# Attention step order, and the second layernorm split off from the down projection and deferred in the plan

A Trainium2 kernel in raw Bass, reviewed for correctness before it was run.

## The reference

~~~python
import numpy as np
import jax
import jax.numpy as jnp
def _softmax(x, axis=-1):
    return jax.nn.softmax(x, axis=axis)
def _gelu(x):
    return jax.nn.gelu(x, approximate=True)
def _silu(x):
    return jax.nn.silu(x)
def _sigmoid(x):
    return jax.nn.sigmoid(x)
def _layernorm(x, axis=-1, eps=1e-05):
    m = jnp.mean(x, axis=axis, keepdims=True)
    v = jnp.var(x, axis=axis, keepdims=True)
    return (x - m) / jnp.sqrt(v + eps)
def _scatter_add(tgt, idx, src, axis=0):
    return tgt.at[idx].add(src)
def _segment_sum(src, seg, n):
    return jax.ops.segment_sum(src, seg, n)
kernel_name = 'mk_seq_postln_d1_jaxref_r4_7abe9d'
def setup_inputs(seed: int=0):
    np.random.seed(seed)
    _w = jnp.asarray
    def _L0_attn_setup():
        import math
        import jax, jax.numpy as jnp
        import numpy as np
        B, T, D_MODEL, N_HEADS = (2, 512, 256, 16)
        HEAD_DIM = D_MODEL // N_HEADS
        def _alibi_slopes(n_heads: int) -> np.ndarray:
            def pow2(n):
                start = 2.0 ** (-(8.0 / n))
                return [start * start ** i for i in range(n)]
            if math.log2(n_heads).is_integer():
                s = pow2(n_heads)
            else:
                cp = 2 ** math.floor(math.log2(n_heads))
                base = pow2(cp)
                extra = pow2(2 * cp)[1::2]
                s = base + extra[:n_heads - cp]
            return np.asarray(s, dtype=np.float32)
        SLOPES = jnp.asarray(_alibi_slopes(N_HEADS))
        key = jax.random.key(seed)
        k1, k2, k3 = jax.random.split(key, 3)
        x = jax.random.normal(k1, (B, T, D_MODEL), dtype=jnp.float32)
        Wqkv = jax.random.normal(k2, (D_MODEL, 3 * D_MODEL), dtype=jnp.float32) * 0.02
        Wout = jax.random.normal(k3, (D_MODEL, D_MODEL), dtype=jnp.float32) * 0.02
        return {'x': x, 'Wqkv': Wqkv, 'Wout': Wout}
    _L0_attn_in = _L0_attn_setup()
    def _L0_ffn_setup():
        import jax, jax.numpy as jnp
        import numpy as np
        DIM = 256
        HIDDEN = 768
        SCALE = 1.0 / 127.0
        def _dequant(w_int, dtype):
            return w_int.astype(dtype) * jnp.asarray(SCALE, dtype)
        key = jax.random.key(seed)
        k_x, k_g, k_u, k_d = jax.random.split(key, 4)
        x = jax.random.normal(k_x, (4, 512, DIM), dtype=jnp.float32)
        w_gate = jax.random.randint(k_g, (HIDDEN, DIM), -127, 128, dtype=jnp.int32)
        w_up = jax.random.randint(k_u, (HIDDEN, DIM), -127, 128, dtype=jnp.int32)
        w_down = jax.random.randint(k_d, (DIM, HIDDEN), -127, 128, dtype=jnp.int32)
        return {'x': x, 'w_gate': w_gate, 'w_up': w_up, 'w_down': w_down}
    _L0_ffn_in = _L0_ffn_setup()
    _d = {'L0_attn_x': _L0_attn_in['x'], 'L0_attn_Wqkv': _L0_attn_in['Wqkv'], 'L0_attn_Wout': _L0_attn_in['Wout'], 'L0_ffn_w_gate': _L0_ffn_in['w_gate'], 'L0_ffn_w_up': _L0_ffn_in['w_up'], 'L0_ffn_w_down': _L0_ffn_in['w_down']}
    _x0 = _d['L0_attn_x']
    _d['L0_attn_x'] = jax.random.normal(jax.random.fold_in(jax.random.key(seed), 1), (32, 512, 256), dtype=_x0.dtype)
    del _x0
    return _d
def reference(L0_attn_x, L0_attn_Wqkv, L0_attn_Wout, L0_ffn_w_gate, L0_ffn_w_up, L0_ffn_w_down):
    def _L0_attn_ref(x, Wqkv, Wout):
        import math
        import jax, jax.numpy as jnp
        import numpy as np
        B, T, D_MODEL, N_HEADS = (2, 512, 256, 16)
        HEAD_DIM = D_MODEL // N_HEADS
        def _alibi_slopes(n_heads: int) -> np.ndarray:
            def pow2(n):
                start = 2.0 ** (-(8.0 / n))
                return [start * start ** i for i in range(n)]
            if math.log2(n_heads).is_integer():
                s = pow2(n_heads)
            else:
                cp = 2 ** math.floor(math.log2(n_heads))
                base = pow2(cp)
                extra = pow2(2 * cp)[1::2]
                s = base + extra[:n_heads - cp]
            return np.asarray(s, dtype=np.float32)
        SLOPES = jnp.asarray(_alibi_slopes(N_HEADS))
        Bc, Tc, Dc = x.shape
        qkv = x @ Wqkv
        q, k, v = jnp.split(qkv, 3, axis=-1)
        q = q.reshape(Bc, Tc, N_HEADS, HEAD_DIM)
        k = k.reshape(Bc, Tc, N_HEADS, HEAD_DIM)
        v = v.reshape(Bc, Tc, N_HEADS, HEAD_DIM)
        scale = 1.0 / math.sqrt(HEAD_DIM)
        logits = jnp.einsum('bihd,bjhd->bhij', q, k) * scale
        pos = jnp.arange(Tc, dtype=jnp.float32)
        rel = pos[None, :] - pos[:, None]
        logits = logits + SLOPES[None, :, None, None] * rel[None, None, :, :]
        causal = pos[:, None] >= pos[None, :]
        logits = jnp.where(causal[None, None, :, :], logits, -jnp.inf)
        attn = jax.nn.softmax(logits, axis=-1)
        out = jnp.einsum('bhij,bjhd->bihd', attn, v).reshape(Bc, Tc, Dc)
        return out @ Wout
    def _L0_ffn_ref(x, w_gate, w_up, w_down):
        import jax, jax.numpy as jnp
        import numpy as np
        DIM = 256
        HIDDEN = 768
        SCALE = 1.0 / 127.0
        def _dequant(w_int, dtype):
            return w_int.astype(dtype) * jnp.asarray(SCALE, dtype)
        wg = _dequant(w_gate, x.dtype)
        wu = _dequant(w_up, x.dtype)
        wd = _dequant(w_down, x.dtype)
        gate = jnp.einsum('bsd,hd->bsh', x, wg)
        up = jnp.einsum('bsd,hd->bsh', x, wu)
        h = jax.nn.silu(gate) * up
        return jnp.einsum('bsh,dh->bsd', h, wd)
    x = L0_attn_x
    x = _layernorm(x + _L0_attn_ref(x, L0_attn_Wqkv, L0_attn_Wout), axis=-1)
    x = _layernorm(x + _L0_ffn_ref(x, L0_ffn_w_gate, L0_ffn_w_up, L0_ffn_w_down), axis=-1)
    return x
_drawn_inputs = setup_inputs
def setup_inputs(seed=0):
    import zlib
    import numpy as np
    out = dict(_drawn_inputs(seed))
    spreads = {}
    factors = {}
    for name, (base, spread) in spreads.items():
        noise = np.random.default_rng([zlib.crc32(name.encode()), seed]).standard_normal(out[name].shape)
        drawn = base * np.exp(spread * noise) if base else spread * noise
        out[name] = jnp.asarray(drawn.astype(out[name].dtype))
    for name, factor in factors.items():
        out[name] = (out[name] * factor).astype(out[name].dtype)
    return out
~~~

## The kernel before

This version passed the check below.

Parts that the change does not touch are left out, as marked.

~~~python
from contextlib import ExitStack
import numpy as np
import concourse.bass as bass
from concourse import mybir
F32 = mybir.dt.float32
F32R = mybir.dt.float32r
BF16 = mybir.dt.bfloat16
I32 = mybir.dt.int32
ALU = mybir.AluOpType
ACT = mybir.ActivationFunctionType
AX = mybir.AxisListType
P = 128
HALF = P // 2
HEADS, HEAD_DIM = 16, 16
UNIT_HEADS = P // HEAD_DIM
UNIT_PAIRS = UNIT_HEADS // 2
GROUP = 4
BANK, BANKS = 512, 8
TILES = 5
EDGE_ROWS = HALF // 4
ALIBI_ROWS, COARSE_ROWS = 4, 10
MAX_LO_ROW, MAX_HI_ROW = HALF - 5, HALF - 1
PASS1_ROWS = MAX_HI_ROW
MASKED = -1.5e38
COARSELY_MASKED = -2.0 ** 100
EPS = 1e-5
W_SCALE = float(np.float32(1.0 / 127.0))
QB2_PARTS, QB0, QB1, QB3, QB2 = 0, 3, 4, 5, 6
MAX_PLANES = 7
PV_PARTS = ((0, 1), (1, 4))
S, F, V = "scores", "first", "pv"
NORM_BEHIND = 4
ATTENTION = ((S, 0), (F, 0), (S, 1), (F, 1), (S, 2), (F, 2), (V, -2, 1, 0), (S, 3), (F, 3), (F, 4), (S, 4), (V, -2, 1, 1),
             (F, 5), (S, 5), (F, 6), (S, 6), (F, 7), (V, -1, 0, 0), (V, -1, 0, 1), (S, 7), (F, 8), (S, 8), (F, 9), (S, 9))
H_BUFFERS = 4
def alibi_slopes():
    start = 2.0 ** (-(8.0 / HEADS))
    return np.asarray([start * start ** i for i in range(HEADS)], dtype=np.float32)
def constants(tokens, scale):
    slopes = alibi_slopes() / np.float32(scale)
    slope_hi = (slopes.view(np.uint32) & np.uint32(0xFFFFF000)).view(np.float32)
    slope_lo = slopes - slope_hi
    position = np.arange(tokens, dtype=np.float32) - tokens // 2
    ones = np.ones(tokens, np.float32)
    rows = np.zeros((2, 2, 2, EDGE_ROWS, UNIT_PAIRS, tokens), np.float32)
    stretch = np.arange(tokens) // -(-tokens // COARSE_ROWS)
    for h in range(HEADS):
        q, k = (rows[h // UNIT_HEADS, side, h % 2, :, h % UNIT_HEADS // 2] for side in range(2))
        q[0], k[0] = slope_hi[h] * ones, position
        q[1], k[1] = slope_lo[h] * ones, position
        q[2], k[2] = position, -slope_hi[h] * ones
        q[3], k[3] = position, -slope_lo[h] * ones
        for s in range(COARSE_ROWS):
            q[ALIBI_ROWS + s] = stretch == s
            k[ALIBI_ROWS + s] = np.where(stretch > s, np.float32(COARSELY_MASKED), np.float32(0))
        k[EDGE_ROWS - 2] = k[EDGE_ROWS - 1] = -ones
    identity = np.eye(P, dtype=np.float32)
    stair = np.where(np.arange(HALF)[None, :] > np.arange(HALF)[:, None], np.float32(MASKED), np.float32(0)).astype(np.float32)
    stair[HALF - 1] = MASKED
    turned = np.zeros((2, HALF, P), np.float32)
    turned[0, :, :HALF] = turned[1, :, :HALF] = turned[1, :, HALF:] = np.eye(HALF)
    turned[:, HALF - 1, :] = 0
    turned[1, HALF - 1, :HALF] = 1
    planes = [turned[0], turned[1], np.concatenate([stair, stair], 1)]
    return rows, np.stack([identity] + [np.concatenate([table, table]) for table in planes], 1)
class Plan:
    def __init__(self, batches):
        self.batches, self.units = batches, 2 * batches
        self.order, self.norms_due = [], []
        self.banks, self.before = {}, {}
        self.user, self.used = [None] * BANKS, list(range(-BANKS, 0))
        for w in range(-2, self.units + 5):
            self.attention(w)
            self.rest(w)
        self.norms()
    def add(self, *step):
        self.order.append(step)
    def occupy(self, step, banks):
        self.banks[step] = banks
        self.before[step] = list(dict.fromkeys(self.user[i] for i in banks if self.user[i] is not None))
        for i in banks:
            self.user[i], self.used[i] = step, len(self.order)
        self.add(*step)
    def resume(self, step, earlier):
        self.banks[step] = self.banks[earlier]
        for i in self.banks[step]:
            self.user[i], self.used[i] = step, len(self.order)
        self.add(*step)
    def norms(self):
        for step in self.norms_due:
            self.add(*step)
        self.norms_due = []
    def take(self, *step):
        self.occupy(step, [min(range(BANKS), key=lambda i: self.used[i])])
    def by_age(self, pairs):
        return sorted(pairs, key=lambda i: max(self.used[2 * i:2 * i + 2]))
    def has(self, u):
        return 0 <= u < self.units
    def attention(self, w):
        pairs = self.by_age(range(BANKS // 2))
        score_pairs, first_pairs = [pairs[0], pairs[2]], [pairs[1], pairs[3]]
        held = None
        for what, k, *rest in ATTENTION:
            if what == F and self.has(w):
                pair = first_pairs[k % 2]
                self.occupy(("first", w, k), [2 * pair, 2 * pair + 1])
                self.add("row_max", w, k)
            elif what == S and self.has(w - 1):
                pair = next(p for p in self.by_age(score_pairs) if p != held)
                self.occupy(("scores", w - 1, k), [2 * pair, 2 * pair + 1])
                self.add("exp", w - 1, k)
                self.add("select", w - 1, k)
                if k == NORM_BEHIND:
                    self.norms()
            elif what == V and self.has(w + k):
                u, (g, part) = w + k, rest
                if part == 0:
                    held = self.by_age(score_pairs)[0]
                    self.occupy(("pv", u, g, 0), [2 * held])
                else:
                    self.resume(("pv", u, g, 1), ("pv", u, g, 0))
                    self.add("pv_copy", u, g)
                    self.add("send", u, g)
                    if g == 1:
                        self.add("fetch", u)
                    held = None
        self.norms()
        if self.has(w):
            self.add("combine", w)
    def split(self, *step):
        self.take(*step)
        self.add("split_hi", *step)
        self.add("split_lo", *step)
    def transposed(self, what, n):
        for c in range(2):
            self.split(what, n, c)
    def project(self, u, side):
        if self.has(u):
            self.split("project", u, side)
            if side == 1:
                self.add("spread", u)
    def values(self, b, t0):
        self.take("values", b, t0)
        self.add("values_out", b, t0)
    def max_row(self, u):
        if self.has(u):
            self.split("max_row", u)
    def project_out(self, b, t0):
        self.take("out", b, t0)
        self.add("residual1", b, t0)
    def gate_up(self, b, part, tiles):
        for m in tiles:
            self.take("gate_up", b, part, m)
            self.add("tanh", b, part, m)
            self.add("silu", b, part, m)
            if m > 0:
                self.add("split_h", b, part, m - 1)
    def down(self, b, part):
        self.add("split_h", b, part, 5)
        self.take("down", b, part)
        self.add("residual2", b, part)
        self.add("norm2", b, part)
    def rest(self, w):
        k, part = w // 2, 1 - w % 2
        ffn = k - 2 - part
        has_ffn = 0 <= ffn < self.batches
        has_out = part == 1 and 0 <= k - 2 < self.batches
        if self.has(w + 1):
            self.add("gather", w + 1)
        if self.has(w - 3):
            self.add("divide", w - 3)
        if not has_ffn:
            self.max_row(w)
            if self.has(w):
                self.add("store_max", w)
        if w == 0:
            self.add("load_ffn_weights")
        if part == 0:
            if has_ffn:
                self.transposed("x1", ffn)
            self.project(w + 2, 0)
            if w == -1:
                if self.batches > 1:
                    self.add("load_x", 1)
                self.add("split_w", 2)
                self.add("split_w", 3)
            if has_ffn:
                self.max_row(w)
        if has_ffn:
            self.gate_up(ffn, part, range(0, 2))
        if self.has(w - 3):
            self.add("attn_hi", w - 3)
            self.add("attn_lo", w - 3)
        if part == 1 and has_ffn:
            self.max_row(w)
        if has_ffn and self.has(w):
            self.add("store_max", w)
        if self.has(w - 2):
            self.add("recip", w - 2)
            self.add("send_recip", w - 2)
        if part == 0 and 0 <= k - 1 < self.batches:
            self.add("load_residual", k - 1)
        if has_ffn:
            self.gate_up(ffn, part, range(2, 3))
        if w == -2:
            self.add("split_w", 0)
        if part == 1 and 0 <= k + 1 < self.batches:
            self.transposed("x", k + 1)
            if w >= 0 and k + 2 < self.batches:
                self.add("load_x", k + 2)
        if w == -2:
            self.add("fill_edges", 0)
            self.add("split_w", 1)
        if has_ffn:
            self.gate_up(ffn, part, range(3, 4))
        if has_out:
            self.project_out(k - 2, 0)
            self.project_out(k - 2, 2)
        if has_ffn:
            self.gate_up(ffn, part, range(4, 6))
        if part == 1:
            self.project(w + 2, 0)
        elif 0 <= k + 1 < self.batches:
            self.values(k + 1, 0)
            self.values(k + 1, 2)
        if has_out:
            self.add("stats1", k - 2, 0)
            self.add("stats1", k - 2, 2)
        if has_ffn:
            self.down(ffn, part)
            self.norms_due.append(("store_out", ffn, part))
        if has_out:
            self.add("norm1", k - 2, 0)
            self.norms_due.append(("norm1", k - 2, 2))
        self.project(w + 2, 1)
        if w == -1:
            self.add("fill_edges", 1)
        if w == 1:
            self.ffn_weights()
        if self.has(w - 2):
            self.add("fetch_recip", w - 2)
    def ffn_weights(self):
        self.add("as_float")
        for which, tiles, parts in ((0, 2, 6), (1, 2, 6), (2, 6, 2)):
            for c in range(tiles):
                for r0 in range(0, parts, 4):
                    self.take("weight", which, c, r0)
                    self.add("weight_out", which, c, r0)
def tally(order, *kinds):
    return {step: i + 1 for i, step in enumerate(s for s in order if s[0] in kinds)}
class Once:
    def __init__(self, engine):
        self.engine, self.reached = engine, {}
    def wait_ge(self, sem, value):
        if value > self.reached.get(sem.name, 0):
            self.reached[sem.name] = value
            self.engine.wait_ge(sem, value)
def build(nc, x, w_qkv, w_out, w_gate, w_up, w_down, edge_rows, squares, out):
    batches, tokens, dim = x.shape
    hidden = w_gate.shape[0]
    blocks = tokens // P
    kd = dim // P
    kh = hidden // P
    scale = HEAD_DIM ** -0.5
    units = batches * 2
    half_tokens = tokens // 2
    assert tokens == BANK and HEADS == 2 * UNIT_HEADS and kd == 2 and blocks == 4 and kh == 6
    plan = Plan(batches)
    order = plan.order
    n_work = tally(order, "x", "x1", "project", "values", "max_row", "out", "gate_up", "down", "weight")
    n_first, n_row_max, n_combine = tally(order, "first"), tally(order, "row_max"), tally(order, "combine")
    n_scores, n_exp, n_select, n_pv = tally(order, "scores"), tally(order, "exp"), tally(order, "select"), tally(order, "pv")
    n_hi, n_lo = tally(order, "split_hi"), tally(order, "split_lo")
    n_values, n_pv_copy = tally(order, "values_out"), tally(order, "pv_copy")
    n_recip, n_divide, n_attn_hi, n_attn_lo = tally(order, "recip"), tally(order, "divide"), tally(order, "attn_hi"), tally(order, "attn_lo")
    n_tanh, n_silu, n_split_h = tally(order, "tanh"), tally(order, "silu"), tally(order, "split_h")
    n_weight = tally(order, "weight_out")
    n_residual1, n_residual2 = tally(order, "residual1"), tally(order, "residual2")
    n_norm1, n_norm2 = tally(order, "norm1"), tally(order, "norm2")
    weights_turned = len(n_weight)
    with ExitStack() as ctx:
        def sb(name, shape, dt=F32):
            return ctx.enter_context(nc.sbuf_tensor(name, shape, dt))
        def ps(name, shape, dt=F32):
            return ctx.enter_context(nc.psum_tensor(name, shape, dt))
        def sem(name):
            return ctx.enter_context(nc.semaphore(name))
        wqkv_hi, wqkv_lo = sb("wqkv_hi", [P, kd, 3 * dim], F32R), sb("wqkv_lo", [P, kd, 3 * dim], F32R)
        wout_hi, wout_lo = sb("wout_hi", [P, kd, dim], F32R), sb("wout_lo", [P, kd, dim], F32R)
        wgate_t, wup_t = sb("wgate_t", [P, kd, hidden], F32R), sb("wup_t", [P, kd, hidden], F32R)
        wdown_t = sb("wdown_t", [P, kh, dim], F32R)
        ident = sb("ident", [P, P])
        turned, stair = sb("turned", [P, 2, P], BF16), sb("stair", [P, 2, HALF], BF16)
        minus_half = sb("minus_half", [P, 2])
        q_rows = [sb(f"q_rows{i}", [P, UNIT_PAIRS, tokens], F32R) for i in range(2)]
        k_rows = [sb(f"k_rows{i}", [P, UNIT_PAIRS, tokens], F32R) for i in range(2)]
        staged_hi, staged_lo = sb("staged_hi", [P, 2, tokens], F32R), sb("staged_lo", [P, 2, tokens], F32R)
        v_ones = [sb(f"v_ones{i}", [P, blocks, HEADS, 2 * HEAD_DIM]) for i in range(2)]
        x_sb = sb("x_sb", [P, blocks, dim])
        xt_hi, xt_lo = sb("xt_hi", [P, kd, tokens], F32R), sb("xt_lo", [P, kd, tokens], F32R)
        probs = [sb(f"probs{i}", [P, TILES, 2, tokens]) for i in range(2)]
        row_max = [sb(f"row_max{i}", [P, MAX_PLANES, 2, UNIT_PAIRS]) for i in range(2)]
        max_hi, max_lo = sb("max_hi", [UNIT_HEADS, tokens], F32R), sb("max_lo", [UNIT_HEADS, tokens], F32R)
        pv_t = [sb(f"pv_t{i}", [P, tokens]) for i in range(2)]
        attn = [sb(f"attn{i}", [P, tokens]) for i in range(2)]
        recips = [sb(f"recips{i}", [P, tokens]) for i in range(2)]
        sums = [sb(f"sums{i}", [P, UNIT_HEADS * tokens // P]) for i in range(2)]
        small_recips = [sb(f"small_recips{i}", [P, UNIT_HEADS * tokens // P]) for i in range(2)]
        attn_hi, attn_lo = sb("attn_hi", [P, kd, tokens], F32R), sb("attn_lo", [P, kd, tokens], F32R)
        x1 = [sb(f"x1_{i}", [P, blocks, dim]) for i in range(2)]
        x1t_hi, x1t_lo = sb("x1t_hi", [P, kd, tokens], F32R), sb("x1t_lo", [P, kd, tokens], F32R)
        stats1, moments1 = sb("stats1", [P, blocks, 6]), sb("moments1", [P, blocks, 2])
        stats2, moments2 = sb("stats2", [P, 2, 6]), [sb(f"moments2_{i}", [P, 2, 2]) for i in range(2)]
        var1, mean1, rstd1 = sb("var1", [P, blocks]), sb("mean1", [P, blocks]), sb("rstd1", [P, blocks])
        var2, mean2, rstd2 = sb("var2", [P, 2]), sb("mean2", [P, 2]), sb("rstd2", [P, 2])
        h_fulls = sb("h_fulls", [P, H_BUFFERS, half_tokens])
# ... lines 317 to 320 left out
        bounce = nc.dram_tensor("bounce", [2, 4, P, tokens], F32, kind="Internal").ap()
        pv_bounce = nc.dram_tensor("pv_bounce", [2, 2, GROUP, 2, HEAD_DIM, tokens], F32, kind="Internal").ap()
        recip_bounce = nc.dram_tensor("recip_bounce", [2, UNIT_HEADS, tokens], F32, kind="Internal").ap()
        edge_copy = nc.dram_tensor("edge_copy", list(edge_rows.shape), F32, kind="Internal").ap()
# ... lines 325 to 346 left out
        s_residual1, s_stats1, s_moments1 = sem("s_residual1"), sem("s_stats1"), sem("s_moments1")
        s_residual2, s_stats2, s_moments2 = sem("s_residual2"), sem("s_stats2"), sem("s_moments2")
        s_select, s_h_hi, s_split_h = sem("s_select"), sem("s_h_hi"), sem("s_split_h")
        s_var1, s_rstd1, s_norm1, s_var2, s_rstd2, s_norm2 = (sem(n) for n in ("s_var1", "s_rstd1", "s_norm1", "s_var2", "s_rstd2", "s_norm2"))
        edge_fills, gathers, stores = 2, 7, 2
        CONSTS_READY, AS_FLOAT, SPLIT_W = 6, 7, (0, 4, 8, 10, 12)
# ... lines 353 to 361 left out
        split_tiles = {
            "x": lambda n, c: (P, xt_hi[:, c, :], xt_lo[:, c, :]),
            "x1": lambda n, c: (P, x1t_hi[:, c, :], x1t_lo[:, c, :]),
            "project": lambda u, side: (P, staged_hi[:, side, :], staged_lo[:, side, :]),
            "max_row": lambda u: (UNIT_HEADS, max_hi[:, :], max_lo[:, :]),
        }
        def bank_emptied(step):
# ... lines 369 to 374 left out
            if step[0] == "down":
                return s_residual2, n_residual2[("residual2",) + step[1:]]
            if step[0] == "weight":
                return s_weight, n_weight[("weight_out",) + step[1:]]
# ... lines 379 to 387 left out
        def _(sync):
# ... lines 389 to 394 left out
            sync.dma_start(raw_out, w_out.rearrange("(k p) n -> p k n", p=P)).then_inc(s_out_in, 16)
            for step in order:
                kind, key = step[0], step[1:]
                if kind == "load_x":
# ... lines 399 to 401 left out
                elif kind == "load_residual":
                    m, = key
                    if m >= 2:
                        e.wait_ge(s_residual2, n_residual2["residual2", m - 2, 1])
                    else:
                        e.wait_ge(s_weight, weights_turned)
# ... lines 408 to 416 left out
                elif kind == "spread":
                    u, = key
                    z = u % 2
                    e.wait_ge(s_hi, n_hi["split_hi", "project", u, 1])
                    e.wait_ge(s_lo, n_lo["split_lo", "project", u, 1])
                    if u >= 2:
                        e.wait_ge(s_gathered[z], (u // 2) * 16 * gathers)
# ... lines 424 to 467 left out
                elif kind == "fetch_recip":
# ... lines 469 to 477 left out
                    sync.dma_start(recips[z][:, :], wide).then_inc(s_recip_fetched[z], 16)
                elif kind == "store_out":
                    b, part = key
                    e.wait_ge(s_norm2, 2 * n_norm2["norm2", b, part])
                    sync.dma_start(out[b, part * 2 * P:(part + 1) * 2 * P, :].rearrange("(t p) d -> p t d", p=P),
                                   result[part][:, :, :]).then_inc(s_result_out[part], 16)
# ... lines 484 to 486 left out
        def _(tensor):
# ... lines 488 to 492 left out
            def both(o, lhs, rhs, start, stop):
                for s in range(2):
                    made = mm(o(s), lhs(s * HALF), rhs(s * HALF), start, stop, tile_position=(s * HALF, 0))
                return made
            for step in order:
                kind, key = step[0], step[1:]
                for user in plan.before.get(step, []):
                    e.wait_ge(*bank_emptied(user))
                if kind in ("x", "x1"):
# ... lines 502 to 512 left out
                    made.then_inc(s_work, 1)
                elif kind == "project":
                    u, side = key
                    bank = bank_of(step)
# ... lines 517 to 629 left out
                elif kind == "down":
                    b, part = key
                    bank = bank_of(step)
                    for m in range(kh):
                        e.wait_ge(s_split_h, n_split_h["split_h", b, part, m])
                        for n, hh in enumerate((h_hi, h_lo)):
                            for t in range(2):
# ... lines 637 to 651 left out
        def _(scalar):
            e = Once(scalar)
            for step in order:
                kind, key = step[0], step[1:]
                if kind == "split_hi":
# ... lines 657 to 661 left out
                    if what == "x" and i >= 1:
                        e.wait_ge(s_work, n_work["values", i - 1, 2])
                        e.wait_ge(s_work, n_work["project", 2 * i - 1, 1])
                    if what == "project" and i >= 1:
                        e.wait_ge(s_bounced[(i - 1) % 2], ((i - 1) // 2 + 1) * 16 * 4)
                    if what == "x1" and i >= 1:
# ... lines 668 to 702 left out
                elif kind == "tanh":
# ... lines 704 to 709 left out
                    scalar.activation(h_full[i % H_BUFFERS][:, :], bank[:, 0:half_tokens], ACT.Tanh, scale=0.5 * W_SCALE).then_inc(s_tanh, 1)
                elif kind == "split_h":
                    b, part, m = key
                    e.wait_ge(s_silu, n_silu["silu", b, part, m])
# ... lines 714 to 731 left out
        def _(vector):
# ... lines 733 to 739 left out
            vector.tensor_copy(stair[:, :, :], squares_sb[:, 3, :].rearrange("p (b n) -> p b n", b=2)).then_inc(s_ready, 1)
            silu_halves = 0
            for step in order:
                kind, key = step[0], step[1:]
                if kind == "split_lo":
                    rows, hi, lo = split_tiles[key[0]](*key[1:])
                    bank = bank_of(key)
                    e.wait_ge(s_hi, n_hi[("split_hi",) + key])
                    vector.tensor_tensor(lo, bank[0:rows, :], hi.bitcast(F32), ALU.subtract).then_inc(s_lo, 1)
                elif kind == "row_max":
                    u, i = key
                    g, tile = i // TILES, i % TILES
                    pair = pair_of(("first", u, i))
                    maxima = row_max[u % 2]
                    p = 2 * g + tile // 2
                    e.wait_ge(s_first, n_first["first", u, i])
                    if u >= 2:
                        e.wait_ge(s_work, n_work["max_row", u - 2])
                    if tile == 4:
                        vector.tensor_reduce(maxima[:, QB1, :, 2 * g:2 * g + 2], pair[:, :, :].rearrange("p s (a n) -> p s a n", a=2),
                                             AX.X, ALU.max).then_inc(s_row_max, 1)
                    elif tile % 2 == 0:
                        vector.tensor_reduce(maxima[:, QB3, :, p], pair[:, :, :], AX.X, ALU.max).then_inc(s_row_max, 1)
                    else:
                        vector.tensor_reduce(maxima[:, QB2_PARTS:QB0 + 1, :, p].rearrange("p b s -> p s b"),
                                             pair[:, :, :].rearrange("p s (b n) -> p s b n", n=P), AX.X, ALU.max).then_inc(s_row_max, 1)
                elif kind == "combine":
                    u, = key
                    maxima = row_max[u % 2]
                    e.wait_ge(s_row_max, n_row_max["row_max", u, 2 * TILES - 1])
                    vector.tensor_reduce(maxima[:, QB2, :, :], maxima[:, QB2_PARTS:QB0, :, :].rearrange("p b s q -> p s q b"),
                                         AX.X, ALU.max).then_inc(s_combine, 1)
                elif kind == "recip":
                    u, = key
                    z = u % 2
                    e.wait_ge(s_fetched[z], (u // 2 + 1) * 16 * 2)
                    if u >= 2:
                        e.wait_ge(s_recip_sent[z], (u // 2) * 16)
                    vector.reciprocal(small_recips[z][:, :], sums[z][:, :]).then_inc(s_recip, 1)
                elif kind == "residual1":
                    b, t0 = key
                    bank = bank_of(("out", b, t0))
                    e.wait_ge(s_work, n_work["out", b, t0])
                    e.wait_ge(s_x1_in[b % 2], 16 * (b // 2 + 1))
                    if b >= 1:
                        e.wait_ge(s_norm1, 2 * n_norm1["norm1", b - 1, t0])
                    vector.tensor_tensor(x1[b % 2][:, t0:t0 + 2, :], bank.rearrange("p (t d) -> p t d", t=2),
                                         x1[b % 2][:, t0:t0 + 2, :], ALU.add).then_inc(s_residual1, 1)
                elif kind == "stats1":
                    b, t0 = key
                    e.wait_ge(s_residual1, n_residual1["residual1", b, t0])
                    if b >= 1:
                        e.wait_ge(s_var1, 2 * n_norm1["norm1", b - 1, t0])
                    for t in range(t0, t0 + 2):
                        made = vector.bn_stats(stats1[:, t, :], x1[b % 2][:, t, :])
                    made.then_inc(s_stats1, 1)
                    e.wait_ge(s_stats1, n_residual1["residual1", b, t0])
                    for t in range(t0, t0 + 2):
                        made = vector.bn_aggr(moments1[:, t, :], stats1[:, t, :])
                    made.then_inc(s_moments1, 1)
                elif kind == "silu":
                    b, part, m = key
                    z = (n_silu[step] - 1) % H_BUFFERS
                    bank = bank_of(("gate_up", b, part, m))
                    e.wait_ge(s_tanh, n_tanh["tanh", b, part, m])
                    vector.scalar_tensor_tensor(h_full[z][:, :], h_full[z][:, :], 1.0, bank[:, 0:half_tokens],
                                                ALU.add, ALU.mult).then_inc(s_silu_half, 1)
                    silu_halves += 1
                    e.wait_ge(s_silu_half, silu_halves)
                    vector.scalar_tensor_tensor(h_full[z][:, :], h_full[z][:, :], 0.5 * W_SCALE * W_SCALE,
                                                bank[:, half_tokens:2 * half_tokens], ALU.mult, ALU.mult).then_inc(s_silu, 1)
                elif kind == "residual2":
                    b, part = key
                    t0 = part * 2
                    bank = bank_of(("down", b, part))
                    e.wait_ge(s_work, n_work["down", b, part])
                    if b >= 1:
                        e.wait_ge(s_result_out[part], 16 * b)
                        e.wait_ge(s_norm2, 2 * n_norm2["norm2", b - 1, part])
                    vector.scalar_tensor_tensor(result[part][:, :, :], bank.rearrange("p (t d) -> p t d", t=2), W_SCALE,
                                                x1[b % 2][:, t0:t0 + 2, :], ALU.mult, ALU.add).then_inc(s_residual2, 1)
                    e.wait_ge(s_residual2, n_residual2[step])
                    for t in range(2):
                        made = vector.bn_stats(stats2[:, t, :], result[part][:, t, :])
                    made.then_inc(s_stats2, 1)
                    e.wait_ge(s_stats2, n_residual2[step])
                    for t in range(2):
                        made = vector.bn_aggr(moments2[part][:, t, :], stats2[:, t, :])
                    made.then_inc(s_moments2, 1)
                elif kind == "split_w":
                    part, = key
                    if part < 2:
                        e.wait_ge(s_qkv_in, 16)
                        cuts = [side * dim + part * P for side in range(2)]
                        raw = [raw_qkv[:, :, c:c + P].rearrange("p k (h a) -> p k a h", h=UNIT_PAIRS) for c in cuts]
                        hi, lo = ([t[:, :, c:c + P].rearrange("p k (a h) -> p k a h", h=UNIT_PAIRS) for c in cuts] for t in (wqkv_hi, wqkv_lo))
                    elif part == 2:
                        raw, hi, lo = ([t[:, :, 2 * dim:3 * dim]] for t in (raw_qkv, wqkv_hi, wqkv_lo))
                    else:
                        e.wait_ge(s_out_in, 16)
                        raw, hi, lo = [raw_out], [wout_hi[:, :, :]], [wout_lo[:, :, :]]
                    for n in range(len(raw)):
                        vector.tensor_copy(hi[n], raw[n]).then_inc(s_split_w, 1)
                    e.wait_ge(s_split_w, SPLIT_W[part] + len(raw))
                    for n in range(len(raw)):
                        vector.tensor_tensor(lo[n], raw[n], hi[n].bitcast(F32), ALU.subtract).then_inc(s_split_w, 1)
                elif kind == "as_float":
                    e.wait_ge(s_ffn_in, 16 * AS_FLOAT)
                    for target in [t for r, t in gate_f + up_f] + down_f:
                        vector.tensor_copy(target, target.bitcast(I32)).then_inc(s_float, 1)
        @block.gpsimd
        def _(pool):
            e = Once(pool)
            for step in order:
                kind, key = step[0], step[1:]
                if kind == "select":
                    u, i = key
                    g, tile = i // TILES, i % TILES
                    e.wait_ge(s_exp, n_exp["exp", u, i])
                    if tile == 4:
                        diagonals = [probs[g][:, 4, :, :].rearrange("p s (a n) -> p (s a) n", a=2)[:, :, 0:P]]
                    elif tile % 2 == 0:
                        diagonals = [probs[g][:, tile, :, 0:P]]
                    else:
                        diagonals = [probs[g][:, tile, :, 0:P], probs[g][:, tile, :, 3 * P:4 * P]]
                    for diagonal in diagonals:
                        made = pool.affine_select(out=diagonal, in_=diagonal, compare_op=ALU.is_ge, fill=0.0, base=0,
                                                  pattern=[[0, diagonal.shape[1]], [1, P]], channel_multiplier=-1)
                    made.then_inc(s_select, 1)
                elif kind == "split_h":
                    b, part, m = key
                    e.wait_ge(s_h_hi, n_split_h[step])
                    pool.tensor_tensor(h_lo[:, m, :], h_full[(n_split_h[step] - 1) % H_BUFFERS][:, :],
                                       h_hi[:, m, :].bitcast(F32), ALU.subtract).then_inc(s_split_h, 1)
                elif kind == "divide":
                    u, = key
                    z = u % 2
                    e.wait_ge(s_fetched[z], (u // 2 + 1) * 16 * 2)
                    e.wait_ge(s_recip_fetched[z], (u // 2 + 1) * 16)
                    pool.tensor_tensor(attn[z][:, :], attn[z][:, :], recips[z][:, :], ALU.mult).then_inc(s_divide, 1)
                elif kind == "attn_lo":
                    u, = key
                    e.wait_ge(s_attn_hi, n_attn_hi["attn_hi", u])
                    pool.tensor_tensor(attn_lo[:, u % 2, :], attn[u % 2][:, :], attn_hi[:, u % 2, :].bitcast(F32),
                                       ALU.subtract).then_inc(s_attn_lo, 1)
                elif kind == "norm1":
                    b, t0 = key
                    n, half = n_norm1[step], slice(t0, t0 + 2)
                    e.wait_ge(s_moments1, n_residual1["residual1", b, t0])
                    pool.tensor_scalar(var1[:, half], moments1[:, half, 1], EPS, 1.0, ALU.add, ALU.mult).then_inc(s_var1, 1)
                    pool.tensor_scalar(mean1[:, half], moments1[:, half, 0], -1.0, 0.0, ALU.mult, ALU.add).then_inc(s_var1, 1)
                    e.wait_ge(s_var1, 2 * n)
                    pool.tensor_tensor(rstd1[:, half], var1[:, half], minus_half[:, :], ALU.pow).then_inc(s_rstd1, 1)
                    e.wait_ge(s_rstd1, n)
                    for t in range(t0, t0 + 2):
                        pool.tensor_scalar(x1[b % 2][:, t, :], x1[b % 2][:, t, :], mean1[:, t:t + 1],
                                           rstd1[:, t:t + 1], ALU.add, ALU.mult).then_inc(s_norm1, 1)
                elif kind == "norm2":
                    b, part = key
                    n = n_norm2[step]
                    e.wait_ge(s_moments2, n)
                    pool.tensor_scalar(var2[:, :], moments2[part][:, :, 1], EPS, 1.0, ALU.add, ALU.mult).then_inc(s_var2, 1)
                    pool.tensor_scalar(mean2[:, :], moments2[part][:, :, 0], -1.0, 0.0, ALU.mult, ALU.add).then_inc(s_var2, 1)
                    e.wait_ge(s_var2, 2 * n)
                    pool.tensor_tensor(rstd2[:, :], var2[:, :], minus_half[:, :], ALU.pow).then_inc(s_rstd2, 1)
                    e.wait_ge(s_rstd2, n)
                    for t in range(2):
                        pool.tensor_scalar(result[part][:, t, :], result[part][:, t, :], mean2[:, t:t + 1],
                                           rstd2[:, t:t + 1], ALU.add, ALU.mult).then_inc(s_norm2, 1)
_INS = ["L0_attn_x", "L0_attn_Wqkv", "L0_attn_Wout", "L0_ffn_w_gate", "L0_ffn_w_up", "L0_ffn_w_down"]
def kernel(**inputs):
# ... lines 911 to 916 left out
    for name, a in named:
        arrays[name] = a
        args.append(nc.dram_tensor(name, a.shape, mybir.dt.from_np(a.dtype), kind="ExternalInput").ap())
    out = nc.dram_tensor("out", inputs["L0_attn_x"].shape, F32, kind="ExternalOutput").ap()
# ... lines 921 to 923 left out
~~~

## The change

The change reorders the interleaved attention steps so that score, first-pass and PV matmuls alternate more evenly, with each PV accumulation spread around other matmuls. It splits the second layernorm's statistics out of `residual2` into a `stats2` step that runs one window later, together with `norm2`, so that VectorE and GpSimd do not stall at the end of a window. The last `split_h` and the second projection are moved ahead of the down projection, so that their latency is hidden too. The arithmetic is meant to stay the same.

~~~diff
--- before.py
+++ after.py
@@ -29,10 +29,10 @@
 MAX_PLANES = 7
 PV_PARTS = ((0, 1), (1, 4))
 S, F, V = "scores", "first", "pv"
 NORM_BEHIND = 4
-ATTENTION = ((S, 0), (F, 0), (S, 1), (F, 1), (S, 2), (F, 2), (V, -2, 1, 0), (S, 3), (F, 3), (F, 4), (S, 4), (V, -2, 1, 1),
-             (F, 5), (S, 5), (F, 6), (S, 6), (F, 7), (V, -1, 0, 0), (V, -1, 0, 1), (S, 7), (F, 8), (S, 8), (F, 9), (S, 9))
+ATTENTION = ((S, 0), (F, 0), (S, 1), (F, 1), (V, -2, 1, 0), (F, 2), (S, 2), (F, 3), (V, -2, 1, 1), (S, 3), (F, 4), (S, 4),
+             (F, 5), (S, 5), (F, 6), (S, 6), (F, 7), (V, -1, 0, 0), (F, 8), (S, 7), (V, -1, 0, 1), (S, 8), (F, 9), (S, 9))
 H_BUFFERS = 4
 def alibi_slopes():
     start = 2.0 ** (-(8.0 / HEADS))
     return np.asarray([start * start ** i for i in range(HEADS)], dtype=np.float32)
@@ -65,14 +65,15 @@
     return rows, np.stack([identity] + [np.concatenate([table, table]) for table in planes], 1)
 class Plan:
     def __init__(self, batches):
         self.batches, self.units = batches, 2 * batches
-        self.order, self.norms_due = [], []
+        self.order, self.norms_due, self.stats_due = [], [], []
         self.banks, self.before = {}, {}
         self.user, self.used = [None] * BANKS, list(range(-BANKS, 0))
         for w in range(-2, self.units + 5):
             self.attention(w)
             self.rest(w)
+        self.second_norms()
         self.norms()
     def add(self, *step):
         self.order.append(step)
     def occupy(self, step, banks):
@@ -89,8 +90,14 @@
     def norms(self):
         for step in self.norms_due:
             self.add(*step)
         self.norms_due = []
+    def second_norms(self):
+        for b, part in self.stats_due:
+            self.add("stats2", b, part)
+            self.add("norm2", b, part)
+            self.norms_due.append(("store_out", b, part))
+        self.stats_due = []
     def take(self, *step):
         self.occupy(step, [min(range(BANKS), key=lambda i: self.used[i])])
     def by_age(self, pairs):
         return sorted(pairs, key=lambda i: max(self.used[2 * i:2 * i + 2]))
@@ -155,12 +162,11 @@
             self.add("silu", b, part, m)
             if m > 0:
                 self.add("split_h", b, part, m - 1)
     def down(self, b, part):
-        self.add("split_h", b, part, 5)
         self.take("down", b, part)
         self.add("residual2", b, part)
-        self.add("norm2", b, part)
+        self.stats_due.append((b, part))
     def rest(self, w):
         k, part = w // 2, 1 - w % 2
         ffn = k - 2 - part
         has_ffn = 0 <= ffn < self.batches
@@ -197,8 +203,10 @@
             self.add("store_max", w)
         if self.has(w - 2):
             self.add("recip", w - 2)
             self.add("send_recip", w - 2)
+        if part == 1:
+            self.second_norms()
         if part == 0 and 0 <= k - 1 < self.batches:
             self.add("load_residual", k - 1)
         if has_ffn:
             self.gate_up(ffn, part, range(2, 3))
@@ -217,23 +225,25 @@
             self.project_out(k - 2, 0)
             self.project_out(k - 2, 2)
         if has_ffn:
             self.gate_up(ffn, part, range(4, 6))
+            self.add("split_h", ffn, part, 5)
+        if part == 0 or not has_ffn:
+            self.second_norms()
         if part == 1:
             self.project(w + 2, 0)
         elif 0 <= k + 1 < self.batches:
             self.values(k + 1, 0)
             self.values(k + 1, 2)
         if has_out:
             self.add("stats1", k - 2, 0)
             self.add("stats1", k - 2, 2)
+        self.project(w + 2, 1)
         if has_ffn:
             self.down(ffn, part)
-            self.norms_due.append(("store_out", ffn, part))
         if has_out:
             self.add("norm1", k - 2, 0)
             self.norms_due.append(("norm1", k - 2, 2))
-        self.project(w + 2, 1)
         if w == -1:
             self.add("fill_edges", 1)
         if w == 1:
             self.ffn_weights()
@@ -817,13 +827,15 @@
                         e.wait_ge(s_result_out[part], 16 * b)
                         e.wait_ge(s_norm2, 2 * n_norm2["norm2", b - 1, part])
                     vector.scalar_tensor_tensor(result[part][:, :, :], bank.rearrange("p (t d) -> p t d", t=2), W_SCALE,
                                                 x1[b % 2][:, t0:t0 + 2, :], ALU.mult, ALU.add).then_inc(s_residual2, 1)
-                    e.wait_ge(s_residual2, n_residual2[step])
+                elif kind == "stats2":
+                    b, part = key
+                    e.wait_ge(s_residual2, n_residual2["residual2", b, part])
                     for t in range(2):
                         made = vector.bn_stats(stats2[:, t, :], result[part][:, t, :])
                     made.then_inc(s_stats2, 1)
-                    e.wait_ge(s_stats2, n_residual2[step])
+                    e.wait_ge(s_stats2, n_residual2["residual2", b, part])
                     for t in range(2):
                         made = vector.bn_aggr(moments2[part][:, t, :], stats2[:, t, :])
                     made.then_inc(s_moments2, 1)
                 elif kind == "split_w":
~~~

## The check

The check is the build for the chip, then a run in the instruction-level simulator with its race detector on. The run must end, and the outputs must be finite and agree with the reference within bounds. The ways it can end:

A. it passes
B. a data race: two accesses to the same memory (SBUF, PSUM or DRAM) that nothing orders, a PSUM bank conflict among them
C. a semaphore race: a wait that different increments can meet, or an increment or clear that is not ordered with a wait and can change what the wait sees
D. deadlock or hang: instructions wait on each other for ever, whether the build finds the cycle, the simulator stops, or the run times out
E. NaN or inf turns up in an output or on the way
F. wrong values: finite, but they differ from the reference by more than the check allows
G. a read of memory that was never written or still holds another tile's data, or an access out of bounds
H. the build refuses the kernel: no space, an operand or instruction that the hardware rules do not allow, or a check of the builder such as low-precision accumulation
I. the chip stops the program with an error

## The review, before the run

Every engine walks its part of one list, `plan.order`, and the wait values come from `tally` over that list. A deadlock therefore needs a wait on a step that comes later in the list. A race needs an ordering that came only from the old positions.

**Deferred norm, `result[part]`.** `down(b, part)` in `rest(w)` emits `residual2` and appends to `stats_due`. `rest(w+1)` emits `stats2` and `norm2`, and puts `store_out` in `norms_due`. `attention(w+2)` flushes that. The next writer of the same buffer, `residual2(b+1, part)`, is in `rest(w+2)`. Its waits, `s_result_out[part] >= 16*b` and `s_norm2 >= 2*n_norm2[...]`, both name earlier steps. This is the tightest margin in the change, and it holds.

**Both flush points.** With `part == 1` the flush follows `send_recip`. Otherwise it follows `gate_up(4..6)`. Both come before that window's `down`, so `stats_due` holds at most one entry. The last `down(batches-1, 1)` is at `w = units+4`, the last trip. The added `self.second_norms()` before the final `self.norms()` emits its stats, norm and store.

**Read after write on VectorE.** The Trainium skill's VectorE page says the drain does not protect a same-engine read of fresh data. `stats2` keeps an explicit wait on `s_residual2` before `bn_stats`, and one on `s_stats2` before `bn_aggr`. `Once` cannot elide the first, because VectorE waits on `s_residual2` nowhere else. The order of `stats2` equals that of `residual2` and `norm2`, so the counts n agree, including `e.wait_ge(s_moments2, n)`.

**Single `stats2` tile.** `bn_aggr(n)` precedes `residual2(n+1)`, and `bn_stats(n+1)` waits for that one, which is the old chain. `moments2[part]` is rewritten only after `residual2` has waited for `norm2(b-1, part)`. `mean2`, `var2` and `rstd2` stay in GpSimd program order as before.

**Lost self-wait.** VectorE no longer synchronises right after `residual2`. The other same-engine reads have waits of their own: `s_row_max` for `combine`, `s_silu_half`, `s_residual1`, `s_stats1`, `s_split_w`.

**Attention, PSUM banks.** Take score pairs A and B. S0 takes A and S1 takes B. V part 0 holds A. S2 must take B because of `if p != held`. Part 1 resumes A. S3 then takes B, the older pair, and waits for `exp` 2, which is earlier. Between `(V,-1,0,0)` and `(V,-1,0,1)` only F8 and S7 run, and S7 again avoids the held pair. First-pass matmuls use disjoint pairs. No other matmul touches the held bank between parts, so its written-bits survive; the skill's PSUM page says a `first_mm` on that bank clears them. The next user of the bank waits for the emptying of `("pv", u, g, 1)`, through `resume`.

**`probs`.** PV(w-2, 1) reads `probs[1]` and ends before S5 of window w overwrites it. PV(w-1, 0) follows S4, so all its tiles are selected, and it ends before S0 of the next window. PE order, together with `exp`'s wait on `s_scores`, puts these reads before the overwrites even if the omitted wait of `exp` on `s_pv` were weak.

**`split_h` 5.** It moves after `silu` 5 and stays before `down`. Its sequence relative to `silu` is unchanged, so `% H_BUFFERS` picks the same buffers. `h_hi`/`h_lo` of the previous `down` belong to an earlier window.

**`project(w+2, 1)`.** It still follows side 0 and the x transposes, and `spread` follows its splits. `fill_edges(1)` and `fetch_recip` still come later. Its bank goes through `take` and `before`.

**Sync queue.** `send` and `fetch` for `w-2` now precede the flushed `store_out`. Each waits only on earlier work. The relative order of `send`, `fetch`, `spread` and `gather` is unchanged, so the DMA counts stand.

**Window edges.** V parts 0 and 1 depend on the same `has(w + k)`, so a pair is never left held. `norms()` also runs at the end of every window without S4.

**Build and numerics.** There is no new tile, shape or semaphore. `stats2` is handled only on VectorE, and the operations and their accumulation order are the same.

Least trust: the `result[part]` chain across two windows, and the omitted `pv`/`exp` waits.

A 92%, B 3%, C 1%, D 2%, E 0.3%, F 0.7%, G 0.5%, H 0.4%, I 0.1%

Forecast: A

## The result

The version failed with a data race.

~~~text
RaceCondition: Single-core race (core 0)
WRITE(mean2) without proper synchronization with prior op READ(mean2) which is Pool instruction #2036, but this WRITE is only synchronized with Pool instructions through #2035.
Prior Instruction I-35455 :  PL TensorScalarPtr wait:S[s_rstd2]>=62 out=[dt.float32@results_set+512:[[1024, 128], [1, 256]]] in=[dt.float32@results_set+512:[[1024, 128], [1, 256]], dt.float32@mean2_set:[[2, 128], [1, 1]], dt.float32@rstd2_set:[[2, 128], [1, 1]]] op0=AluOpType.add reverse0=False op1=AluOpType.mult reverse1=False apply_transpose=False is_tensor_scalar_addr=False is_scalar_tensor_tensor=False is_tensor_tensor_scan=False negate_second_output=False  update:S[s_norm2]++1
Current Instruction I-35461 :  PL TensorScalarPtr out=[dt.float32@mean2_set:[[2, 128], [1, 2]]] in=[dt.float32@moments2_0_set:[[4, 128], [2, 2]], -1, 0] op0=AluOpType.mult reverse0=False op1=AluOpType.add reverse1=False apply_transpose=False is_tensor_scalar_addr=False is_scalar_tensor_tensor=False is_tensor_tensor_scan=False negate_second_output=False  update:S[s_var2]++1
~~~

## The repair

A later version passed the same check. Against the failing version:

~~~diff
--- before.py
+++ after.py
@@ -904,18 +904,20 @@
                     pool.tensor_tensor(rstd1[:, half], var1[:, half], minus_half[:, :], ALU.pow).then_inc(s_rstd1, 1)
                     e.wait_ge(s_rstd1, n)
                     for t in range(t0, t0 + 2):
                         pool.tensor_scalar(x1[b % 2][:, t, :], x1[b % 2][:, t, :], mean1[:, t:t + 1],
                                            rstd1[:, t:t + 1], ALU.add, ALU.mult).then_inc(s_norm1, 1)
                 elif kind == "norm2":
                     b, part = key
                     n = n_norm2[step]
                     e.wait_ge(s_moments2, n)
+                    if n > 1:
+                        e.wait_ge(s_norm2, 2 * (n - 1))
                     pool.tensor_scalar(var2[:, :], moments2[part][:, :, 1], EPS, 1.0, ALU.add, ALU.mult).then_inc(s_var2, 1)
                     pool.tensor_scalar(mean2[:, :], moments2[part][:, :, 0], -1.0, 0.0, ALU.mult, ALU.add).then_inc(s_var2, 1)
                     e.wait_ge(s_var2, 2 * n)
                     pool.tensor_tensor(rstd2[:, :], var2[:, :], minus_half[:, :], ALU.pow).then_inc(s_rstd2, 1)
                     e.wait_ge(s_rstd2, n)
                     for t in range(2):
                         pool.tensor_scalar(result[part][:, t, :], result[part][:, t, :], mean2[:, t:t + 1],
                                            rstd2[:, t:t + 1], ALU.add, ALU.mult).then_inc(s_norm2, 1)
 _INS = ["L0_attn_x", "L0_attn_Wqkv", "L0_attn_Wout", "L0_ffn_w_gate", "L0_ffn_w_up", "L0_ffn_w_down"]
~~~

## Why

The fault is in `norm2`, which uses the single tile `mean2` on every call. Its last two instructions read `mean2[:, t:t + 1]`. The next call writes it again with `pool.tensor_scalar(mean2[:, :], moments2[part][:, :, 0], -1.0, 0.0, ALU.mult, ALU.add)`. The code before the change has no direct wait between that read and that write either. An indirect chain ordered them, and the change moves one link of it.

**The old chain.** `down` opened with `split_h` 5, and `norm2` came after `residual2` in the same window. So on GpSimd `split_h(b, part, 5)` followed the previous `norm2`. The down matmul waits for it (`n_split_h["split_h", b, part, m]`), `residual2` waits for the matmul, and the statistics follow. `norm2` then waits on `s_moments2`. That wait proved that `split_h` 5, and every GpSimd instruction before it, was done.

**The new order.** The old layernorm is flushed at `if part == 0 or not has_ffn:`, after `self.add("split_h", ffn, part, 5)`. In a part-0 window the previous `norm2` therefore comes after the `split_h` that the down projection waits for. The next window has part 1 and flushes early, after `send_recip`. Through the down projection, its `s_moments2` wait reaches back only to that older `split_h`.

**The count.** With 32 batches there are 64 units, and `w` runs from -2 to 68.
- At `w = 67`: `k` is 33, the part is 0 and `ffn` is 31. GpSimd issues `split_h(31, 0, 5)`, then `norm2(30, 1)`, call 62.
- At `w = 68`: the part is 1. `attention` adds only a flushed `store_out`. `has(65)` is false, so there is no `divide` or `attn_lo`. GpSimd gets `split_h(31, 1, 0)`, then `norm2(31, 0)`, call 63.

The message matches: the read carries `S[s_rstd2]>=62` and writes `results_set+512`, which fits part 1, tile 0. The write reads `moments2_0_set`, which is part 0. The wait for 62 covers the `pow`, evidently #2035. Nothing covers #2036. The write to `var2` just before is safe, because `var2` was last read by that `pow`.

**Why earlier windows did not trip.** From part 1 to part 0, more `split_h` steps follow the flush and restore the chain. From part 0 to part 1, other GpSimd work whose completion returns through another engine supplies the order. At `w = 66`, the last such window before the failing one, `divide(63)` is followed by `attn_lo`, which waits on `s_attn_hi`. That rests on `attn_hi` waiting for the divide, in lines that are left out.

**The repair.** It consists only of `if n > 1:` and `e.wait_ge(s_norm2, 2 * (n - 1))`. Each `norm2` raises `s_norm2` twice, once per reading instruction, so that value means all reads of the previous call are complete. This is a real ordering at every call, so it cures the fault and does not merely silence the check. It cannot block for ever, since it waits only on earlier GpSimd instructions. The new plan is kept whole, and that version passed.

The attention table and the move of `project(w + 2, 1)` play no part: neither puts any step into the failing window. No run separates the parts of the change. The numbering of #2035 is inferred from the wait printed on the next instruction.

## On a chip

Harm on a chip is not shown and looks unlikely. The Trainium skill's page "GPSIMD Engine Reference" describes stale reads where a different core wrote the partitions; here both accesses cover all 128 partitions, so the core that overwrites a partition's `mean2` is the one that read it, and `split_h(31, 1, 0)` lies between. If the write did overtake the read, finite but wrong layernorm rows would result; no chip run is shown.

## The review in hindsight

The review forecast A with B at 3%. The step that failed is "`mean2`, `var2` and `rstd2` stay in GpSimd program order as before."

It assumed that program order on GpSimd orders a read before a later write. It had just refused to rely on program order for a read after a write on VectorE, and `norm2` itself waits on its own `s_var2` and `s_rstd2`. The words "as before" hid that the old order came through `split_h` 5, `down`, `residual2` and `s_moments2`.

The paragraph on `split_h` 5 compared that step with `silu` and `down`, but not with the previous call of `norm2`, which it now precedes in part-0 windows. Writing out GpSimd's steps for `w = 67` and `w = 68` would have shown `split_h(31, 0, 5)`, the reads of `mean2`, `split_h(31, 1, 0)`, then the write, with no wait that covers the reads. The "Window edges" check looked at held PSUM pairs and `norms()`, not at which waits vanish once attention has drained.

The `result[part]` chain, named as least trusted, was not what failed.

## What to carry to other kernels

When a step is moved in a hand-synchronised plan, list every single-buffered scratch tile it writes and name the wait that orders the write after the previous call's last read, even when both are on one engine. An order that comes through other engines' waits can break when a link moves to the other side of the step. Trace the first and last trips, where the neighbouring work that supplied the order is missing. A direct wait on a count that the previous call's last reads raise does not depend on where the steps of other engines stand.
